# A change to a kernel

A Trainium2 kernel in raw Bass. Each change is traced through the code before it is run; then its result is given, and at the end why.

## The inputs

From the reference program:

~~~python
kernel_name = 'mk_gnn_preln_d2_gnn_r64_7dc5a7'
_drawn_inputs = setup_inputs
def setup_inputs(seed: int=0):
    np.random.seed(seed)
    _w = jnp.asarray
    def _rec_inputs():
        import jax
        import jax.numpy as jnp
        _gk = jax.random.key(seed)
        x = -0.0009044 + 1 * jax.random.normal(jax.random.fold_in(_gk, 1), (100000, 32), jnp.float32)
        src = jax.random.randint(jax.random.fold_in(_gk, 2), (50000,), 0, 100000, jnp.int32)
        dst = jax.random.randint(jax.random.fold_in(_gk, 3), (50000,), 0, 100000, jnp.int32)
        _o = jnp.argsort(dst, stable=True)
        src = src[_o]
        dst = dst[_o]
        edge_attr_32 = 0.000196303 + 1.00016 * jax.random.normal(jax.random.fold_in(_gk, 12), (50000, 32), jnp.float32)
        return (x, src, dst, edge_attr_32)
    x, src, dst, edge_attr_32 = _rec_inputs()
    def _L0_gnn_setup():
        import jax, jax.numpy as jnp
        import numpy as np
        N_NODES = 50000
        N_EDGES = 12500
        X_DIM = 32
        E_DIM = 32
        HID = 64
        OUT = 32
        key = jax.random.key(seed)
        ks = jax.random.split(key, 6)
        x = jax.random.normal(ks[0], (N_NODES, X_DIM), dtype=jnp.float32)
        edge_index = jax.random.randint(ks[1], (2, N_EDGES), 0, N_NODES, dtype=jnp.int64)
        edge_attr = jax.random.normal(ks[2], (N_EDGES, E_DIM), dtype=jnp.float32)
        in_dim = 2 * X_DIM + E_DIM
        W1 = jax.random.normal(ks[3], (in_dim, HID), dtype=jnp.float32) * (1.0 / np.sqrt(in_dim))
        b1 = jnp.zeros((HID,), dtype=jnp.float32)
        W2 = jax.random.normal(ks[4], (HID, OUT), dtype=jnp.float32) * (1.0 / np.sqrt(HID))
        b2 = jnp.zeros((OUT,), dtype=jnp.float32)
        return {'x': x, 'edge_index': edge_index, 'edge_attr': edge_attr, 'W1': W1, 'b1': b1, 'W2': W2, 'b2': b2}
    _L0_gnn_all = _L0_gnn_setup()
    _L0_gnn_in = {k: v for k, v in _L0_gnn_all.items() if k in ('W1', 'b1', 'W2', 'b2')}
    del _L0_gnn_all
    def _L1_gnn_setup():
        import jax, jax.numpy as jnp
        import numpy as np
        N_NODES = 100000
        N_EDGES = 25000
        D_FEAT = 32
        key = jax.random.key(seed)
        k1, k2, k3 = jax.random.split(key, 3)
        h = jax.random.normal(k1, (N_NODES, D_FEAT), dtype=jnp.float32)
        src = jax.random.randint(k2, (N_EDGES,), 0, N_NODES, dtype=jnp.int64)
        dst = jax.random.randint(k3, (N_EDGES,), 0, N_NODES, dtype=jnp.int64)
        return {'h': h, 'src': src, 'dst': dst}
    _L1_gnn_all = _L1_gnn_setup()
    _L1_gnn_in = {k: v for k, v in _L1_gnn_all.items() if k in ()}
    del _L1_gnn_all
    return {'x': x, 'src': src, 'dst': dst, 'edge_attr_32': edge_attr_32, 'L0_gnn_W1': _L0_gnn_in['W1'], 'L0_gnn_b1': _L0_gnn_in['b1'], 'L0_gnn_W2': _L0_gnn_in['W2'], 'L0_gnn_b2': _L0_gnn_in['b2']}
def setup_inputs(seed=0):
    import zlib
    import numpy as np
    out = dict(_drawn_inputs(seed))
    spreads = {'L0_gnn_b1': (0.0, 0.505), 'L0_gnn_b2': (0.0, 0.293)}
    factors = {}
    for name, (base, spread) in spreads.items():
        noise = np.random.default_rng([zlib.crc32(name.encode()), seed]).standard_normal(out[name].shape)
        drawn = base * np.exp(spread * noise) if base else spread * noise
        out[name] = jnp.asarray(drawn.astype(out[name].dtype))
    for name, factor in factors.items():
        out[name] = (out[name] * factor).astype(out[name].dtype)
    return out
~~~

## The kernel

This version passes the check below. Parts that the changes do not touch are left out, as marked.

~~~python
from contextlib import ExitStack
import concourse.bass as bass
from concourse import mybir
F32 = mybir.dt.float32
BF16 = mybir.dt.bfloat16
I32 = mybir.dt.int32
ALU = mybir.AluOpType
ACT = mybir.ActivationFunctionType
AX_X = mybir.AxisListType.X
P = 128
EPS = 1e-05
BIG = 3.0e38
OUTSIDE = 1 << 17
RE = 512
NB = 8
BE = NB * P
TILE = 2 * P
SHIFT = 8
HALF = 4
SLOTS = 2
def first(i):
    return isinstance(i, int) and i == 0
def used(eng, signal, count):
    if not first(count):
        eng.wait_ge(signal, count)
def gnn_kernel(nc, x, src, dst, edge_attr, W1, b1, W2, b2, out):
    N, D = x.shape
    E = src.shape[0]
    IN, HID = W1.shape
    G = 2 * -(-E // BE)
    FULL = E // RE
    TAIL = E - FULL * RE
    C = G * RE // P
    CR = RE // P
    J = C // NB
    NT = -(-N // TILE)
    W = HALF - 1
    LASTP = (N - (NT - 1) * TILE) // 2
    LT = NT - 1 - (J - 1) * NB
    STEPS = 2 * J * NB
    M = STEPS // NB
    SJ = -(-STEPS // P)
    NX = (J - 1) // 4
    FK = (E - (J - 1) * BE) // P
    RK = E - (J - 1) * BE - FK * P
    TURNS = (J + 1) // 2
# ... lines 47 to 49 left out
    masks = nc.dram_tensor("segment_masks", (G, RE), F32, kind="Internal").ap()
    ends_dram = nc.dram_tensor("chunk_ends", (G, CR), F32, kind="Internal").ap()
    steps_dram = nc.dram_tensor("merge_steps", (2, SJ * P), I32, kind="Internal").ap()
    x2 = nc.dram_tensor("x_after_layer_0", (N, D), F32, kind="Internal").ap()
    xsrc = nc.dram_tensor("x_at_src", (J, P, NB, D), F32, kind="Internal").ap()
    with ExitStack() as ctx:
        def sb(name, shape, dt=F32):
            return ctx.enter_context(nc.sbuf_tensor(name, shape, dt))
        def sem(name):
            return ctx.enter_context(nc.semaphore(name))
        def sems(name, n=SLOTS):
            return [sem(f"{name}{u}") for u in range(n)]
# ... lines 62 to 67 left out
        node_of = sb("node_of", [P, TILE], BF16)
        tile_base = sb("tile_base", [P, C])
# ... lines 70 to 73 left out
        eps_sb = sb("eps_sb", [P, 1])
# ... lines 75 to 77 left out
        dst_col = sb("dst_col", [P, C])
        SLOT_T, PREV, TILES, CHUNKS, SLOT_C, WORDS = 0, NB, NB + 4, 2 * NB + 4, 3 * NB + 4, 4 * NB + 4
        steps = sb("steps", [1, M, WORDS], I32)
        zero_bf = sb("zero_bf", [D, HALF * 2 * (D + 1)], BF16)
        flat = edges[:, :, :].rearrange("p c d -> p (c d)")
        def piece(k, dt=F32):
            v = flat[0:G, k * RE:(k + 1) * RE]
            return v if dt == F32 else v.bitcast(dt)
# ... lines 86 to 88 left out
        before = flat[:, o:o + SJ * C].rearrange("p (j c) -> p j c", c=C)
# ... lines 90 to 115 left out
        pick = sb("pick", [P, 2, HALF, 2, P])
        shared = [sb(f"shared{k}", [P, BE]) for k in range(3)]
        pick_bf = shared[2][:, :].bitcast(BF16).rearrange("p (f q h n) -> p f q h n", f=2, q=HALF, h=2)
        R2 = 2 * NB
        dc = shared[0][:, 0:R2 * D].rearrange("p (r d) -> p r d", d=D)
        dq = shared[0][:, R2 * D:2 * R2 * D].rearrange("p (r d) -> p r d", d=D)
        dy = [shared[1][:, u * R2 * D:(u + 1) * R2 * D].rearrange("p (r d) -> p r d", d=D) for u in range(2)]
        dstat = sb("dstat", [P, 4, R2])
# ... lines 124 to 139 left out
        banks = [ctx.enter_context(nc.psum_tensor(f"banks{k}", [P, BE], F32)) for k in range(3)]
        edge_bank = ctx.enter_context(nc.psum_tensor("edge_bank", [P, RE], F32))
        featT_ps, hidT_ps, msgT_ps = banks[0][0:IN, :], banks[1][0:2 * HID, 0:RE], banks[2][0:2 * D, 0:RE]
        pickT_ps = [banks[0][:, f * RE:(f + 1) * RE].bitcast(BF16) for f in range(2)]
        xdst_ps = [banks[1][:, f * RE:f * RE + HALF * D].rearrange("p (q d) -> p q d", d=D) for f in range(2)]
# ... lines 145 to 159 left out
        pick_ready, pickT_ready, pickT_copied, spread = (sems(n) for n in (
            "pick_ready", "pickT_ready", "pickT_copied", "spread"))
        added = sems("added")
        d_summed, d_centred, d_squared, d_var, d_std, d_recip, d_h, d_ready = (sem(n) for n in (
            "d_summed", "d_centred", "d_squared", "d_var", "d_std", "d_recip", "d_h", "d_ready"))
# ... lines 165 to 178 left out
        pick2_ready, sum_ready = sems("pick2_ready"), sems("sum_ready")
        added2 = sems("added2")
# ... lines 181 to 185 left out
        def pairs(eng, turn):
            turn(0, SLOTS)
            with eng.Fori(1, TURNS - 1) as i:
                turn(i, SLOTS)
            turn(TURNS - 1, 1)
        def node_rows(t, j):
            return t[j * NB * TILE:(j + 1) * NB * TILE, :].rearrange("(t p h) d -> p t h d", p=P, h=2)
# ... lines 193 to 196 left out
        attr = edge_attr[0:(J - 1) * BE, :].rearrange("(j k p) d -> j p k d", p=P, k=NB)
        def copy_nodes(eng, dram, dram4, tiles, j, done, load):
            def move(s, d):
                (eng.dma_start(s, d) if load else eng.dma_start(d, s)).then_inc(done, 16)
            if isinstance(j, int) and j == J - 1:
                move(tiles[:, 0:LT], dram[n0:n1, :].rearrange("(t p h) d -> p t h d", p=P, h=2))
                move(tiles[0:LASTP, LT], dram[n1:N, :].rearrange("(p h) d -> p h d", h=2))
            else:
                move(tiles, dram4[j])
        def rows(v):
            return v.rearrange("(g e) -> g e", e=RE)
        def one(v):
            return v.rearrange("(g e) -> g e", g=1)
        def step_words(eng, i, at, n, top=C - 1):
            row = steps[0:1, :, :].rearrange("a m w -> a (m w)")
            row = row[:, i * WORDS + at:i * WORDS + at + n] if isinstance(i, int) else row[:, bass.ds(i * WORDS + at, n)]
            _, v = nc.values_load_multi_w_load_instructions(
                row, engines=(eng.engine,), min_val=0, max_val=top,
                skip_runtime_bounds_check_because="the table was clamped to these bounds")
            return v
        @block.sync
        def _(sp):
# ... lines 219 to 228 left out
            def load_x(j):
                used(sp, x_in, 16 * j)
                if isinstance(j, int) and j == J - 1:
                    sp.wait_ge(x_pad, 1)
                sp.sem_inc(sp_held, 1)
                copy_nodes(sp, x, node_x, xn[:, J * NB - NB:J * NB] if isinstance(j, int) and j == J - 1
                           else xn[:, bass.ds(j * NB, NB)], j, x_in, True)
            def store_src(i, u):
                sp.wait_ge(gathered[u], 16 * NB * (i + 1))
                sp.sem_inc(sp_held, 1)
                sp.dma_start(xsrc[i * SLOTS + u], xs[:, u]).then_inc(xs_stored[u], 16)
            def early(i):
                for u in range(SLOTS):
                    load_x(4 * i + 2 * u)
                    load_x(4 * i + 2 * u + 1)
                    store_src(i, u)
# ... lines 245 to 252 left out
            sp.wait_ge(masks_out, 16)
            sp.wait_ge(spread[0], M)
            sp.wait_ge(spread[1], M)
            def load_edges(i, u):
                j = i * SLOTS + u
# ... lines 258 to 274 left out
            def load_penalties(b):
                used(sp, scanned, b)
                sp.sem_inc(sp_held, 1)
                for h in range(2):
                    sp.dma_start(pen_sb[h * D:(h + 1) * D, :], masks[2 * b + h].partition_broadcast(D)
                                 ).then_inc(pen_in, 16)
# ... lines 281 to 285 left out
            def load_x2(i, n):
                for u in range(n):
                    used(sp, final_ready[u], i)
                    sp.sem_inc(sp_held, 1)
                    copy_nodes(sp, x2, node_2, x2n[u].rearrange("p (t h) d -> p t h d", h=2), i * SLOTS + u,
                               x2n_in[u], True)
            pairs(sp, load_x2)
        @block.gpsimd
        def _(pool):
# ... lines 295 to 305 left out
            pool.iota(node_i.rearrange("p (h n) -> p h n", h=2), pattern=[[1, 2], [2, P]], base=0,
                      channel_multiplier=0).then_inc(iotas_ready, 1)
            def gathers(table, indices, copied, landed, free):
                pool.tensor_copy(idx_now[:, 0, :], indices[:, 0:NB]).then_inc(copied[0], 1)
                def turn(i, n):
                    for u in range(n):
# ... lines 312 to 314 left out
                        for k in range(NB):
# ... lines 316 to 323 left out
                            pool.indirect_dma_start(
                                xs[:, u, k, :], None, table,
                                bass.IndirectOffsetOnAxis(ap=idx_now[:, u, k:k + 1], axis=0)).then_inc(landed[u], 16)
                pairs(pool, turn)
            pool.wait_ge(ready, 1)
            gathers(x, src_idx, idx_copied, gathered, lambda i, u: used(pool, xs_stored[u], 16 * i))
            pool.wait_ge(dense_stored, 16 * (J + 1))
            def scatter(i, n):
                for u in range(n):
                    pool.wait_ge(x2_staged[u], i + 1)
                    pool.sem_inc(pool_held, 1)
                    for k in range(NB):
                        pool.indirect_dma_start(
                            x2, bass.IndirectOffsetOnAxis(ap=last_now[:, u, k:k + 1], axis=0),
                            row_now[:, u, k, :], None, bounds_check=N - 1, oob_is_err=False
                        ).then_inc(x2_scattered[u], 16)
            pairs(pool, scatter)
            pool.wait_ge(x2_scattered[0], 16 * NB * TURNS)
            pool.wait_ge(x2_scattered[1], 16 * NB * (TURNS - 1))
            def xs_used(i, u):
                if not first(i):
                    pool.wait_ge(centred2, i * SLOTS + u - 1)
            gathers(x2, src_idx, idx2_copied, gathered2, xs_used)
        @block.vector
        def _(dve):
            chain = [0]
            def link(ins):
                chain[0] += 1
                ins.then_inc(prep, 1)
                dve.wait_ge(prep, chain[0])
            dve.memset(w1_sb[:, :], 0.0).then_inc(weights_zero, 1)
            dve.memset(w2_sb[:, :], 0.0).then_inc(weights_zero, 1)
            dve.memset(zero[:, :], 0.0)
            dve.memset(zero_bf[:, :], 0.0)
            dve.memset(eps_sb[:, :], EPS).then_inc(prep, 1)
            dve.memset(xn[:, NT - 1:C], 0.0).then_inc(x_pad, 1)
            chain[0] += 1
            dve.wait_ge(lists_in, 9 * 16)
            dve.tensor_tensor(same_prev, dst_rows, prev_rows, ALU.is_equal).then_inc(prep, 1)
            dve.tensor_tensor(same_next, dst_rows, next_rows, ALU.is_equal).then_inc(prep, 1)
            dve.tensor_copy(src_f, src_rows).then_inc(prep, 1)
            dve.tensor_copy(dst_f, dst_rows).then_inc(prep, 1)
            chain[0] += 4
            link(dve.tensor_scalar(last_dst, dst_rows.rearrange("g (k e) -> g k e", e=P)[:, :, P - 1],
                                   float(N - 1), None, ALU.min))
            link(dve.tensor_scalar(last_tile, last_dst, SHIFT, None, ALU.arith_shift_right))
            dve.wait_ge(iotas_ready, 4)
            dve.tensor_tensor(ends, last_tile, chunk_i, ALU.add).then_inc(ends_ready, 1)
            dve.tensor_scalar(penalty, same_prev, 1.0, BIG, ALU.subtract, ALU.mult).then_inc(masks_ready, 1)
            dve.scalar_tensor_tensor(last_f, same_next, float(OUTSIDE), dst_rows,
                                     ALU.mult, ALU.add).then_inc(rows_f_ready, 1)
            dve.wait_ge(ident_ready, 1)
            dve.tensor_copy(ident_bf[:, :], ident[:, :]).then_inc(ident_bf_ready, 1)
            dve.tensor_copy(node_of[:, :], node_i)
            dve.tensor_copy(tile_base[:, :], base_i)
            link(dve.tensor_copy(step_f, step_i))
            dve.wait_ge(ends_in, 16)
            link(dve.tensor_tensor(before, ends_all.unsqueeze(1).to_broadcast([P, SJ, C]),
                                   step_f.unsqueeze(2).to_broadcast([P, SJ, C]), ALU.is_lt))
            link(dve.tensor_reduce(count, before, AX_X, ALU.add))
            link(dve.tensor_scalar(a_f, count, float(C - 1), None, ALU.min))
            link(dve.tensor_tensor(b_raw, step_f, a_f, ALU.subtract))
            link(dve.tensor_scalar(b_f, b_raw, float(NT - 1), None, ALU.min))
            dve.tensor_copy(ab_i[:, 0, :], b_f).then_inc(steps_ready, 1)
            dve.tensor_copy(ab_i[:, 1, :], a_f).then_inc(steps_ready, 1)
            for n, idx in enumerate((src_idx, dst_col, last_idx)):
                dve.wait_ge(idxT_ready, n + 1)
                dve.tensor_copy(idx[:, :].rearrange("p (g k) -> p k g", k=CR), idxT_ps[n % 2]).then_inc(idx_ready, 1)
            dve.wait_ge(masks_out, 16)
            dve.wait_ge(steps_out, 32)
            link(dve.memset(edges[:, :, :], 0.0))
            dve.memset(edges[:, :, D:D + 1], 1.0).then_inc(ready, 1)
            dve.wait_ge(steps_in, 32)
            def halves(at, n):
                return steps[0:1, :, at:at + n].rearrange("a m (f q) -> a m f q", q=HALF)
            for at, to, first_at in ((TILES, SLOT_T, PREV), (CHUNKS, SLOT_C, PREV + 2)):
                for f in range(2):
                    v = halves(at, NB)[:, :, f, :]
                    dve.tensor_tensor(halves(to, NB)[:, :, f, :], v, v[:, :, 0:1].to_broadcast([1, M, HALF]),
                                      ALU.subtract)
                    dve.tensor_copy(steps[0:1, 1:M, first_at + f:first_at + f + 1], v[:, 0:M - 1, 0:1]
                                    ).then_inc(table_ready, 1)
            dve.wait_ge(table_ready, 4)
            dve.wait_ge(ready, 1)
            dve.wait_ge(idx_ready, 3)
            def merge(i, picks, pick_done, free, sums, sums_ready, target, prev, totals, between):
                v = step_words(dve, i, PREV, 4 + 2 * NB) if not first(i) else step_words(dve, i, TILES, 2 * NB)
                tiles, chunks = v[-2 * NB:-NB], v[-NB:]
                for f in range(2):
                    used(dve, free[f], i)
                    for q in range(HALF):
                        n = f * HALF + q
                        ins = dve.tensor_scalar(picks[:, f, q].rearrange("p h n -> p (h n)"), node_of[:, :],
                                                tile_base[:, bass.ds(tiles[n], 1)], dst_col[:, bass.ds(chunks[n], 1)],
                                                ALU.add, ALU.is_equal)
                    ins.then_inc(pick_done[f], 1)
                    between(f)
                if not first(i):
                    add(i, v[prev:prev + 2], sums, sums_ready, target, totals, between)
                else:
                    between(2)
                between(3)
            def add(i, where, sums, sums_ready, target, totals, between):
                for f in range(2):
                    dve.wait_ge(sums_ready[f], i)
                    dve.wait_ge(totals[1 - f], i)
                    dve.tensor_tensor(target(where[f]), target(where[f]), sums[f], ALU.add).then_inc(totals[f], 1)
                    if f == 0:
                        between(2)
            def plain(i):
                X = (xn[:, i * NB:(i + 1) * NB] if isinstance(i, int) else xn[:, bass.ds(i * NB, NB)]
                     ).rearrange("p t h d -> p (t h) d")
                S, V, T, R = (dstat[:, n, :] for n in range(4))
                Sb, Rb = (t.unsqueeze(2).to_broadcast([P, R2, D]) for t in (S, R))
                def part(k):
                    if k == 0:
                        dve.wait_ge(x_in, 16 * (i + 1) + (16 if isinstance(i, int) and i == J - 1 else 0))
                        dve.tensor_reduce(S, X, AX_X, ALU.add).then_inc(d_summed, 1)
                    elif k == 1:
                        dve.wait_ge(d_summed, i + 1)
                        dve.scalar_tensor_tensor(dc, Sb, -1.0 / D, X, ALU.mult, ALU.add).then_inc(d_centred, 1)
                    elif k == 2:
                        dve.wait_ge(d_squared, i + 1)
                        dve.tensor_reduce(V, dq, AX_X, ALU.add).then_inc(d_var, 1)
                    else:
                        dve.wait_ge(d_std, i + 1)
                        dve.reciprocal(R, T).then_inc(d_recip, 1)
                        dve.wait_ge(d_recip, i + 1)
                        used(dve, dense_stored, 16 * i)
                        dve.scalar_tensor_tensor(dy[0], dc, 0.0, Rb, ALU.max, ALU.mult).then_inc(d_h, 1)
                        dve.wait_ge(d_h, i + 1)
                        dve.tensor_tensor(dy[0], dy[0], X, ALU.add).then_inc(d_ready, 1)
                return part
            def nothing(k):
                pass
            def at_chunk(a):
                return edges[:, bass.ds(a, HALF), 0:D]
            def spread_turn(i, dense):
                merge(i, pick_bf, pick_ready, pickT_ready, xdst_ps, spread, at_chunk, 2, added,
                      plain(i) if dense else nothing)
            dve.sem_inc(added[1], 1)
            spread_turn(0, True)
            with dve.Fori(1, J - 1) as i:
                spread_turn(i, True)
            spread_turn(J - 1, True)
            with dve.Fori(J, M) as i:
                spread_turn(i, False)
            chunks = step_words(dve, M - 1, CHUNKS, NB)
            add(M, chunks[::HALF], xdst_ps, spread, at_chunk, added, nothing)
            dve.wait_ge(added[1], M + 1)
            dve.wait_ge(d_ready, J)
            dve.wait_ge(dense_stored, 16 * (J + 1))
            dve.wait_ge(weights_in, 96)
            dve.wait_ge(spread[1], M)
            dve.memset(acc[:, C:C + W], 0.0)
            dve.memset(carry[:, :], 0.0).then_inc(carried, 1)
            def scan(b):
                dve.wait_ge(msg_ready, b + 1)
                dve.wait_ge(pen_in, 32 * (b + 1))
                dve.wait_ge(carried, b + 1)
                def half(lo, hi):
                    return dve.tensor_tensor_scan(maxT[lo:hi, :], pen_sb[lo:hi, :], msgT_ps[lo:hi, :],
                                                  carry[lo:hi, 0:1], ALU.add, ALU.max)
                half(0, D).then_inc(scanned_a, 1)
                dve.wait_ge(scanned_a, b + 1)
                dve.tensor_copy(carry[D:2 * D, :], maxT[0:D, RE - 1:RE]).then_inc(carried_b, 1)
                dve.wait_ge(carried_b, b + 1)
                half(D, 2 * D).then_inc(scanned, 1)
            def node_values(i, u):
# ... lines 493 to 496 left out
                dve.tensor_tensor(tmp.rearrange("p (h k) d -> p h k d", h=2), edge_ps.rearrange("p k h d -> p h k d"),
                                  b2_sb[:, :].unsqueeze(1).unsqueeze(1).to_broadcast([P, 2, CR, D]), ALU.add
                                  ).then_inc(biased, 1)
                dve.wait_ge(biased, b + 1)
                dve.tensor_tensor(tmp, tmp, feats[u][:, :, D:2 * D], ALU.max).then_inc(cand_ready, 1)
                used(dve, x2_scattered[u], 16 * NB * i)
                dve.wait_ge(cand_ready, b + 1)
                if isinstance(b, int):
# ... lines 505 to 509 left out
            def layer0(i, u):
                j = i * SLOTS + u
                XD = edges[:, j * NB:(j + 1) * NB, 0:D] if isinstance(j, int) else edges[:, bass.ds(j * NB, NB), 0:D]
                S, V, T, R = (st[:, n] for n in range(4))
                Sb, Rb = (t.unsqueeze(3).to_broadcast([P, 2, NB, D]) for t in (S, R))
                dve.wait_ge(xb_in[u], 16 * (i + 1))
                dve.tensor_reduce(S[:, 0], xb[:, u], AX_X, ALU.add)
                dve.tensor_reduce(S[:, 1], XD, AX_X, ALU.add).then_inc(summed, 1)
                dve.wait_ge(summed, j + 1)
                dve.scalar_tensor_tensor(cen[:, 0], Sb[:, 0], -1.0 / D, xb[:, u], ALU.mult, ALU.add
                                         ).then_inc(centred_s, 1)
                dve.scalar_tensor_tensor(cen[:, 1], Sb[:, 1], -1.0 / D, XD, ALU.mult, ALU.add).then_inc(centred_d, 1)
                dve.tensor_copy((acc[:, j * NB:(j + 1) * NB] if isinstance(j, int) else acc[:, bass.ds(j * NB, NB)]
                                 ).rearrange("p t h d -> p (t h d)"),
                                zero[:, 0:1].to_broadcast([P, R2 * (D + 1)])).then_inc(acc_zero, 1)
                dve.wait_ge(squared, j + 1)
                dve.tensor_reduce(V, sq[:, :, :, :], AX_X, ALU.add).then_inc(var_ready, 1)
                if not first(i):
                    scan(j - SLOTS)
                dve.wait_ge(std_ready, j + 1)
                dve.reciprocal(R, T).then_inc(recip_ready, 1)
                if not first(i):
                    node_values(i - 1, u)
                dve.wait_ge(recip_ready, j + 1)
                for s in range(2):
                    ins = dve.scalar_tensor_tensor(feats[u][:, :, s * D:(s + 1) * D], cen[:, s], 0.0, Rb[:, s],
                                                   ALU.max, ALU.mult)
                ins.then_inc(feats_ready, 1)
            dve.wait_ge(xs_stored[0], 16 * TURNS)
            dve.wait_ge(xs_stored[1], 16 * (TURNS - 1))
            for i in range(2):
                for u in range(SLOTS):
                    layer0(i, u)
            with dve.Fori(2, TURNS - 1) as i:
                for u in range(SLOTS):
                    layer0(i, u)
            layer0(TURNS - 1, 0)
            scan(J - 2)
            node_values(TURNS - 2, 1)
            scan(J - 1)
            node_values(TURNS - 1, 0)
            dve.wait_ge(acc_zero, J)
            def at_tile(b):
                return acc[:, bass.ds(b, HALF)].rearrange("p t h d -> p (t h d)")
            flat_sums = [s.rearrange("p q h d -> p (q h d)") for s in sum_ps]
            def sum_turn(i, between):
                merge(i, pick, pick2_ready, sum_ready, flat_sums, sum_ready, at_tile, 0, added2, between)
            def layer1(i, u):
                j = i * SLOTS + u
                X = xs[:, u]
                H = edges[:, j * NB:(j + 1) * NB, 0:D] if isinstance(j, int) else edges[:, bass.ds(j * NB, NB), 0:D]
                S, V, T, R = (st2[:, n, :] for n in range(4))
                Sb, Rb = (t.unsqueeze(2).to_broadcast([P, NB, D]) for t in (S, R))
                dve.wait_ge(gathered2[u], 16 * NB * (i + 1))
                dve.tensor_reduce(S, X, AX_X, ALU.add).then_inc(summed2, 1)
                dve.wait_ge(summed2, j + 1)
                dve.scalar_tensor_tensor(cen2, Sb, -1.0 / D, X, ALU.mult, ALU.add).then_inc(centred2, 1)
                dve.wait_ge(squared2, j + 1)
                dve.tensor_reduce(V, sq2, AX_X, ALU.add).then_inc(var2, 1)
                dve.wait_ge(std2, j + 1)
                dve.reciprocal(R, T).then_inc(recip2, 1)
                dve.wait_ge(recip2, j + 1)
                dve.scalar_tensor_tensor(H, cen2, 0.0, Rb, ALU.max, ALU.mult).then_inc(h2_ready, 1)
                sum_turn(j, nothing)
            dve.sem_inc(added2[1], 1)
            pairs(dve, lambda i, n: [layer1(i, u) for u in range(n)])
            with dve.Fori(J, M) as i:
                sum_turn(i, nothing)
            tiles = step_words(dve, M - 1, TILES, NB)
            add(M, tiles[::HALF], flat_sums, sum_ready, at_tile, added2, nothing)
            dve.wait_ge(added2[1], M + 1)
            def result(i, n):
                for u in range(n):
                    j = i * SLOTS + u
                    A = (acc[:, j * NB:(j + 1) * NB] if isinstance(j, int) else acc[:, bass.ds(j * NB, NB)]
                         ).rearrange("p t h d -> p (t h) d")
                    deg, rdeg = dstat[:, 0, :], dstat[:, 1, :]
                    dve.tensor_scalar(deg.unsqueeze(2), A[:, :, D:D + 1], 1.0, None, ALU.max).then_inc(deg_ready, 1)
                    dve.wait_ge(deg_ready, j + 1)
                    dve.reciprocal(rdeg, deg).then_inc(rdeg_ready, 1)
                    dve.wait_ge(rdeg_ready, j + 1)
                    used(dve, out_stored[u], 16 * i)
                    dve.tensor_tensor(dy[u], A[:, :, 0:D], rdeg.unsqueeze(2).to_broadcast([P, R2, D]), ALU.mult
                                      ).then_inc(mean_ready, 1)
                    dve.wait_ge(mean_ready, j + 1)
                    dve.wait_ge(x2n_in[u], 16 * (i + 1) + (16 if n == 1 else 0))
                    dve.tensor_tensor(dy[u], dy[u], x2n[u], ALU.add).then_inc(final_ready[u], 1)
            pairs(dve, result)
        @block.scalar
        def _(act):
# ... lines 600 to 611 left out
            act.wait_ge(steps_ready, 2)
            with nc.allow_non_contiguous_dma(reason="a table of 1,792 words"):
                for w in range(2):
                    act.dma_start(steps_dram[w].rearrange("(j p) -> p j", p=P), ab_i[:, w, :]).then_inc(steps_out, 16)
            act.wait_ge(steps_out, 32)
            for w in range(2):
                at = TILES if w == 0 else CHUNKS
                act.dma_start(steps[0:1, :, at:at + NB],
                              steps_dram[w:w + 1, 0:STEPS].rearrange("a (m r) -> a m r", r=NB)).then_inc(steps_in, 16)
            act.wait_ge(weights_in, 96)
            def spread_turn(i, dense):
                for f in range(2):
                    act.wait_ge(pickT_ready[f], i + 1)
                    used(act, spread[f], i)
                    act.activation(pick[:, f].rearrange("p q h n -> p (q h n)"), pickT_ps[f], ACT.Copy
                                   ).then_inc(pickT_copied[f], 1)
                    if dense and f == 0:
                        act.wait_ge(d_centred, i + 1)
                        act.activation(dq, dc, ACT.Square, scale=D ** -0.5).then_inc(d_squared, 1)
                if dense:
                    act.wait_ge(d_var, i + 1)
                    act.activation(dstat[:, 2, :], dstat[:, 1, :], ACT.Sqrt, bias=eps_sb[:, 0:1]).then_inc(d_std, 1)
                    act.wait_ge(d_ready, i + 1)
                    copy_nodes(act, x2, node_2, dy[0].rearrange("p (t h) d -> p t h d", h=2), i, dense_stored, False)
            spread_turn(0, True)
            with act.Fori(1, J - 1) as i:
                spread_turn(i, True)
            spread_turn(J - 1, True)
            with act.Fori(J, M) as i:
                spread_turn(i, False)
            def layer0(i, u):
                j = i * SLOTS + u
                act.wait_ge(centred_s, j + 1)
                act.activation(sq[:, 0], cen[:, 0], ACT.Square, scale=D ** -0.5)
                act.wait_ge(centred_d, j + 1)
                act.activation(sq[:, 1], cen[:, 1], ACT.Square, scale=D ** -0.5).then_inc(squared, 1)
                act.wait_ge(var_ready, j + 1)
                act.activation(st[:, 2], st[:, 1], ACT.Sqrt, bias=eps_sb[:, 0:1]).then_inc(std_ready, 1)
                if not first(j):
                    hidden(j - 1)
                act.wait_ge(featT_ready, j + 1)
                act.activation(featT, featT_ps, ACT.Copy).then_inc(featT_copied, 1)
            def hidden(b):
                act.wait_ge(hidden_ready, b + 1)
                used(act, msg_ready, b)
                act.activation(hidT, hidT_ps, ACT.Relu, bias=b1_sb[:, 0:1]).then_inc(hidden_copied, 1)
            pairs(act, lambda i, n: [layer0(i, u) for u in range(n)])
            hidden(J - 1)
            def layer1(i, u):
                j = i * SLOTS + u
                act.wait_ge(centred2, j + 1)
                act.activation(sq2, cen2, ACT.Square, scale=D ** -0.5).then_inc(squared2, 1)
                act.wait_ge(var2, j + 1)
                act.activation(st2[:, 2, :], st2[:, 1, :], ACT.Sqrt, bias=eps_sb[:, 0:1]).then_inc(std2, 1)
            pairs(act, lambda i, n: [layer1(i, u) for u in range(n)])
            def store(i, n):
                for u in range(n):
                    act.wait_ge(final_ready[u], i + 1)
                    copy_nodes(act, out, node_o, dy[u].rearrange("p (t h) d -> p t h d", h=2), i * SLOTS + u,
                               out_stored[u], False)
            pairs(act, store)
            act.wait_ge(out_stored[0], 16 * (TURNS + 1))
            act.wait_ge(out_stored[1], 16 * (TURNS - 1))
        @block.tensor
        def _(pe):
            pe.wait_ge(ident_ready, 1)
            pe.wait_ge(prep, 5)
            pe.wait_ge(rows_f_ready, 1)
            for n, rows_f in enumerate((src_f, dst_f, last_f)):
                if n >= 2:
                    pe.wait_ge(idx_ready, n - 1)
                for k in range(CR):
                    ins = pe.transpose(idxT_ps[n % 2][:, k, :], rows_f[:, k * P:(k + 1) * P], ident[0:G, 0:G])
                ins.then_inc(idxT_ready, 1)
            pe.wait_ge(ident_bf_ready, 1)
            pe.wait_ge(table_ready, 4)
            def spread_turn(i, dense):
                tiles = step_words(pe, i, TILES, NB)
                slots = step_words(pe, i, SLOT_C, NB, HALF - 1)
                for f in range(2):
                    pe.wait_ge(pick_ready[f], i + 1)
                    used(pe, pickT_copied[f], i)
                    pe.sem_inc(pe_held, 1)
                    for q in range(HALF):
                        for h in range(2):
                            n = q * 2 + h
                            ins = pe.transpose(pickT_ps[f][:, n * P:(n + 1) * P], pick_bf[:, f, q, h, :],
                                               ident_bf[:, :])
                    ins.then_inc(pickT_ready[f], 1)
                if dense:
                    pe.wait_ge(d_summed, i + 1)
                for f in range(2):
                    pe.wait_ge(pickT_copied[f], i + 1)
                    if f:
                        pe.wait_ge(added[1], i + 1)
                    else:
                        used(pe, added[0], i)
                    pe.matmul(xdst_ps[f].rearrange("p q d -> p (q d)"), zero_bf[:, 0:P], zero_bf[:, 0:HALF * D],
                              start=True, stop=True)
                    for q in range(HALF):
                        for h in range(2):
                            n = f * HALF + q
                            ins = pe.matmul(xdst_ps[f][:, bass.ds(slots[n], 1), :].rearrange("p q d -> p (q d)"),
                                            pick[:, f, q, h, :],
                                            xn[:, bass.ds(tiles[f * HALF + q], 1), h, :
                                               ].rearrange("p t d -> p (t d)"),
                                            start=False, stop=True, skip_group_check=True)
                    ins.then_inc(spread[f], 1)
            spread_turn(0, True)
            with pe.Fori(1, J) as i:
                spread_turn(i, True)
            with pe.Fori(J, M) as i:
                spread_turn(i, False)
            pe.wait_ge(weights_in, 96)
            def messages(b):
                pe.wait_ge(hidden_copied, b + 1)
                pe.matmul(msgT_ps, w2_sb[:, :], hidT, start=True, stop=True).then_inc(msg_ready, 1)
            def segmax(b):
                pe.wait_ge(scanned, b + 1)
                used(pe, cand_ready, b)
                pe.sem_inc(pe_held, 1)
                for k in range(CR):
                    ins = pe.transpose(edge_ps[:, k].rearrange("p h d -> p (h d)"), maxT[:, k * P:(k + 1) * P],
                                       ident[0:2 * D, 0:2 * D])
                ins.then_inc(segmax_ready, 1)
            def layer0(i, u):
                j = i * SLOTS + u
                pe.wait_ge(feats_ready, j + 1)
                pe.wait_ge(attr_in[u], 16 * (i + 1) + (16 if isinstance(j, int) and j == J - 1 else 0))
                used(pe, featT_copied, j)
                pe.sem_inc(pe_held, 1)
                for k in range(NB):
                    ins = pe.transpose(featT_ps[:, k * P:(k + 1) * P], feats[u][:, k, :], ident[:, :])
                ins.then_inc(featT_ready, 1)
                if not first(j):
                    messages(j - 1)
                pe.wait_ge(featT_copied, j + 1)
                pe.matmul(hidT_ps, w1_sb[:, HID:3 * HID], featT[:, 0:RE], start=True, stop=False)
                if not first(j):
                    segmax(j - 1)
                pe.matmul(hidT_ps, w1_sb[:, 0:2 * HID], featT[:, RE:BE], start=False, stop=True
                          ).then_inc(hidden_ready, 1)
            pairs(pe, lambda i, n: [layer0(i, u) for u in range(n)])
            messages(J - 1)
            segmax(J - 1)
            pe.wait_ge(cand_ready, J)
            def sum_turn(i, fresh):
                slots = step_words(pe, i, SLOT_T, NB, HALF - 1)
                chunks = step_words(pe, i, CHUNKS, NB)
                if fresh:
                    pe.wait_ge(h2_ready, i + 1)
                for f in range(2):
                    pe.wait_ge(pick2_ready[f], i + 1)
                    if f:
                        pe.wait_ge(added2[1], i + 1)
                    else:
                        used(pe, added2[0], i)
                    pe.matmul(sum_ps[f].rearrange("p q h d -> p (q h d)"), zero_bf[:, 0:P], zero_bf[:, :],
                              start=True, stop=True)
                    for q in range(HALF):
                        for h in range(2):
                            n = f * HALF + q
                            ins = pe.matmul(sum_ps[f][:, bass.ds(slots[n], 1), h, :].rearrange("p q d -> p (q d)"),
                                            pick[:, f, q, h, :],
                                            edges[:, bass.ds(chunks[f * HALF + q], 1), :].rearrange("p c d -> p (c d)"),
                                            start=False, stop=True, skip_group_check=True)
                    ins.then_inc(sum_ready[f], 1)
            sum_turn(0, True)
            with pe.Fori(1, J) as i:
# ... lines 781 to 783 left out
_INS = ['x', 'src', 'dst', 'edge_attr_32', 'L0_gnn_W1', 'L0_gnn_b1', 'L0_gnn_W2', 'L0_gnn_b2']
def kernel(**inputs):
# ... lines 786 to 790 left out
    for name in _INS:
        a = np.ascontiguousarray(inputs[name])
        arrays[f"in_{name}"] = a
        args.append(nc.dram_tensor(f"in_{name}", a.shape, mybir.dt.from_np(a.dtype), kind="ExternalInput").ap())
    out = nc.dram_tensor("out", inputs["x"].shape, F32, kind="ExternalOutput").ap()
# ... lines 796 to 799 left out
~~~

## The check

Each version is built for the chip and then run in the instruction-level simulator with its race detector on. The run must end, and the outputs must be finite and agree with the reference within bounds. A version can fail by a data race, a semaphore race, a deadlock, NaN or inf, wrong values, a read of memory that it has not written, or a refusal by the build. The simulator fills memory that was never written with NaN and refuses most reads of bytes that still belong to an earlier tile.

## Change 1, to the kernel above

~~~diff
--- before.py
+++ after.py
@@ -396,40 +396,27 @@
             dve.wait_ge(steps_in, 32)
             def halves(at, n):
                 return steps[0:1, :, at:at + n].rearrange("a m (f q) -> a m f q", q=HALF)
-            for at, to, first_at in ((TILES, SLOT_T, PREV), (CHUNKS, SLOT_C, PREV + 2)):
+            for at, to, first_at, lag in ((TILES, SLOT_T, PREV, 1), (CHUNKS, SLOT_C, PREV + 2, 2)):
                 for f in range(2):
                     v = halves(at, NB)[:, :, f, :]
                     dve.tensor_tensor(halves(to, NB)[:, :, f, :], v, v[:, :, 0:1].to_broadcast([1, M, HALF]),
                                       ALU.subtract)
-                    dve.tensor_copy(steps[0:1, 1:M, first_at + f:first_at + f + 1], v[:, 0:M - 1, 0:1]
+                    dve.tensor_copy(steps[0:1, lag:M, first_at + f:first_at + f + 1], v[:, 0:M - lag, 0:1]
                                     ).then_inc(table_ready, 1)
             dve.wait_ge(table_ready, 4)
             dve.wait_ge(ready, 1)
             dve.wait_ge(idx_ready, 3)
-            def merge(i, picks, pick_done, free, sums, sums_ready, target, prev, totals, between):
-                v = step_words(dve, i, PREV, 4 + 2 * NB) if not first(i) else step_words(dve, i, TILES, 2 * NB)
-                tiles, chunks = v[-2 * NB:-NB], v[-NB:]
-                for f in range(2):
-                    used(dve, free[f], i)
-                    for q in range(HALF):
-                        n = f * HALF + q
-                        ins = dve.tensor_scalar(picks[:, f, q].rearrange("p h n -> p (h n)"), node_of[:, :],
-                                                tile_base[:, bass.ds(tiles[n], 1)], dst_col[:, bass.ds(chunks[n], 1)],
-                                                ALU.add, ALU.is_equal)
-                    ins.then_inc(pick_done[f], 1)
-                    between(f)
-                if not first(i):
-                    add(i, v[prev:prev + 2], sums, sums_ready, target, totals, between)
-                else:
-                    between(2)
-                between(3)
-            def add(i, where, sums, sums_ready, target, totals, between):
-                for f in range(2):
-                    dve.wait_ge(sums_ready[f], i)
-                    dve.wait_ge(totals[1 - f], i)
-                    dve.tensor_tensor(target(where[f]), target(where[f]), sums[f], ALU.add).then_inc(totals[f], 1)
-                    if f == 0:
-                        between(2)
+            def step_picks(f, picks, tiles, chunks, done):
+                for q in range(HALF):
+                    n = f * HALF + q
+                    ins = dve.tensor_scalar(picks[:, f, q].rearrange("p h n -> p (h n)"), node_of[:, :],
+                                            tile_base[:, bass.ds(tiles[n], 1)], dst_col[:, bass.ds(chunks[n], 1)],
+                                            ALU.add, ALU.is_equal)
+                ins.then_inc(done[f], 1)
+            def add(t, f, where, sums, sums_ready, target, totals):
+                dve.wait_ge(sums_ready[f], t)
+                dve.wait_ge(totals[1 - f], t)
+                dve.tensor_tensor(target(where), target(where), sums[f], ALU.add).then_inc(totals[f], 1)
             def plain(i):
                 X = (xn[:, i * NB:(i + 1) * NB] if isinstance(i, int) else xn[:, bass.ds(i * NB, NB)]
                      ).rearrange("p t h d -> p (t h) d")
@@ -454,22 +441,35 @@
                         dve.wait_ge(d_h, i + 1)
                         dve.tensor_tensor(dy[0], dy[0], X, ALU.add).then_inc(d_ready, 1)
                 return part
-            def nothing(k):
-                pass
             def at_chunk(a):
                 return edges[:, bass.ds(a, HALF), 0:D]
             def spread_turn(i, dense):
-                merge(i, pick_bf, pick_ready, pickT_ready, xdst_ps, spread, at_chunk, 2, added,
-                      plain(i) if dense else nothing)
+                v = step_words(dve, i, PREV + 2, 2 + 2 * NB)
+                for f in range(2):
+                    used(dve, pickT_ready[f], i)
+                    step_picks(f, pick_bf, v[2:2 + NB], v[2 + NB:], pick_ready)
+                part = plain(i) if dense else None
+                if dense:
+                    part(0)
+                    part(1)
+                if not isinstance(i, int) or i >= 2:
+                    for f in range(2):
+                        add(i - 1, f, v[f], xdst_ps, spread, at_chunk, added)
+                if dense:
+                    part(2)
+                    part(3)
             dve.sem_inc(added[1], 1)
             spread_turn(0, True)
-            with dve.Fori(1, J - 1) as i:
+            spread_turn(1, True)
+            with dve.Fori(2, J - 1) as i:
                 spread_turn(i, True)
             spread_turn(J - 1, True)
             with dve.Fori(J, M) as i:
                 spread_turn(i, False)
-            chunks = step_words(dve, M - 1, CHUNKS, NB)
-            add(M, chunks[::HALF], xdst_ps, spread, at_chunk, added, nothing)
+            for t in (M - 1, M):
+                where = step_words(dve, t - 1, CHUNKS, NB)[::HALF]
+                for f in range(2):
+                    add(t, f, where[f], xdst_ps, spread, at_chunk, added)
             dve.wait_ge(added[1], M + 1)
             dve.wait_ge(d_ready, J)
             dve.wait_ge(dense_stored, 16 * (J + 1))
@@ -552,8 +552,12 @@
             def at_tile(b):
                 return acc[:, bass.ds(b, HALF)].rearrange("p t h d -> p (t h d)")
             flat_sums = [s.rearrange("p q h d -> p (q h d)") for s in sum_ps]
-            def sum_turn(i, between):
-                merge(i, pick, pick2_ready, sum_ready, flat_sums, sum_ready, at_tile, 0, added2, between)
+            def sum_turn(i):
+                v = step_words(dve, i, PREV, 4 + 2 * NB)
+                for f in range(2):
+                    if not first(i):
+                        add(i, f, v[f], flat_sums, sum_ready, at_tile, added2)
+                    step_picks(f, pick, v[4:4 + NB], v[4 + NB:], pick2_ready)
             def layer1(i, u):
                 j = i * SLOTS + u
                 X = xs[:, u]
@@ -570,13 +574,14 @@
                 dve.reciprocal(R, T).then_inc(recip2, 1)
                 dve.wait_ge(recip2, j + 1)
                 dve.scalar_tensor_tensor(H, cen2, 0.0, Rb, ALU.max, ALU.mult).then_inc(h2_ready, 1)
-                sum_turn(j, nothing)
+                sum_turn(j)
             dve.sem_inc(added2[1], 1)
             pairs(dve, lambda i, n: [layer1(i, u) for u in range(n)])
             with dve.Fori(J, M) as i:
-                sum_turn(i, nothing)
-            tiles = step_words(dve, M - 1, TILES, NB)
-            add(M, tiles[::HALF], flat_sums, sum_ready, at_tile, added2, nothing)
+                sum_turn(i)
+            where = step_words(dve, M - 1, TILES, NB)[::HALF]
+            for f in range(2):
+                add(M, f, where[f], flat_sums, sum_ready, at_tile, added2)
             dve.wait_ge(added2[1], M + 1)
             def result(i, n):
                 for u in range(n):
@@ -620,17 +625,17 @@
                               steps_dram[w:w + 1, 0:STEPS].rearrange("a (m r) -> a m r", r=NB)).then_inc(steps_in, 16)
             act.wait_ge(weights_in, 96)
             def spread_turn(i, dense):
+                if dense:
+                    act.wait_ge(d_centred, i + 1)
+                    act.activation(dq, dc, ACT.Square, scale=D ** -0.5).then_inc(d_squared, 1)
+                    act.wait_ge(d_var, i + 1)
+                    act.activation(dstat[:, 2, :], dstat[:, 1, :], ACT.Sqrt, bias=eps_sb[:, 0:1]).then_inc(d_std, 1)
                 for f in range(2):
                     act.wait_ge(pickT_ready[f], i + 1)
                     used(act, spread[f], i)
                     act.activation(pick[:, f].rearrange("p q h n -> p (q h n)"), pickT_ps[f], ACT.Copy
                                    ).then_inc(pickT_copied[f], 1)
-                    if dense and f == 0:
-                        act.wait_ge(d_centred, i + 1)
-                        act.activation(dq, dc, ACT.Square, scale=D ** -0.5).then_inc(d_squared, 1)
                 if dense:
-                    act.wait_ge(d_var, i + 1)
-                    act.activation(dstat[:, 2, :], dstat[:, 1, :], ACT.Sqrt, bias=eps_sb[:, 0:1]).then_inc(d_std, 1)
                     act.wait_ge(d_ready, i + 1)
                     copy_nodes(act, x2, node_2, dy[0].rearrange("p (t h) d -> p t h d", h=2), i, dense_stored, False)
             spread_turn(0, True)
@@ -685,9 +690,7 @@
                 ins.then_inc(idxT_ready, 1)
             pe.wait_ge(ident_bf_ready, 1)
             pe.wait_ge(table_ready, 4)
-            def spread_turn(i, dense):
-                tiles = step_words(pe, i, TILES, NB)
-                slots = step_words(pe, i, SLOT_C, NB, HALF - 1)
+            def transposes(i):
                 for f in range(2):
                     pe.wait_ge(pick_ready[f], i + 1)
                     used(pe, pickT_copied[f], i)
@@ -698,14 +701,17 @@
                             ins = pe.transpose(pickT_ps[f][:, n * P:(n + 1) * P], pick_bf[:, f, q, h, :],
                                                ident_bf[:, :])
                     ins.then_inc(pickT_ready[f], 1)
+            def spread_rows(t, dense):
+                tiles = step_words(pe, t, TILES, NB)
+                slots = step_words(pe, t, SLOT_C, NB, HALF - 1)
                 if dense:
-                    pe.wait_ge(d_summed, i + 1)
+                    pe.wait_ge(d_summed, t + 1)
                 for f in range(2):
-                    pe.wait_ge(pickT_copied[f], i + 1)
+                    pe.wait_ge(pickT_copied[f], t + 1)
                     if f:
-                        pe.wait_ge(added[1], i + 1)
+                        pe.wait_ge(added[1], t + 1)
                     else:
-                        used(pe, added[0], i)
+                        used(pe, added[0], t)
                     pe.matmul(xdst_ps[f].rearrange("p q d -> p (q d)"), zero_bf[:, 0:P], zero_bf[:, 0:HALF * D],
                               start=True, stop=True)
                     for q in range(HALF):
@@ -717,11 +723,16 @@
                                                ].rearrange("p t d -> p (t d)"),
                                             start=False, stop=True, skip_group_check=True)
                     ins.then_inc(spread[f], 1)
-            spread_turn(0, True)
-            with pe.Fori(1, J) as i:
+            def spread_turn(i, dense):
+                transposes(i)
+                spread_rows(i - 1, dense)
+            transposes(0)
+            spread_turn(1, True)
+            with pe.Fori(2, J + 1) as i:
                 spread_turn(i, True)
-            with pe.Fori(J, M) as i:
+            with pe.Fori(J + 1, M) as i:
                 spread_turn(i, False)
+            spread_rows(M - 1, False)
             pe.wait_ge(weights_in, 96)
             def messages(b):
                 pe.wait_ge(hidden_copied, b + 1)
~~~

### Trace

1. The hunks in order.
 - Table hunk: the chunk "previous" words 10 and 11 of `steps` are filled from two rows back (`lag` 2). The tile words 8 and 9 keep lag 1.
 - `merge` is split into `step_picks` and a per-half `add`.
 - Vector `spread_turn`: loads from `PREV + 2`, writes both halves of picks, then parts 0 and 1, then `add(i - 1)`, then parts 2 and 3. The tail adds for t = M-1 and M.
 - Vector `sum_turn`: loads from `PREV` on every turn and alternates add and picks.
 - Scalar `spread_turn`: Square and Sqrt move ahead of the two PSUM copies.
 - Tensor: `transposes(i)` is followed by `spread_rows(i - 1)`, with an epilogue `spread_rows(M - 1)`.

2. Constants: J = 49, G = 98, C = 392, NT = 391, STEPS = 784, M = 98, TURNS = 25. The words of a row are SLOT_T 0-7, PREV 8-11, TILES 12-19, CHUNKS 20-27, SLOT_C 28-35, WORDS = 36.

3. Table copy shapes. With lag 2 the destination is `steps[0:1, 2:98, 10+f:11+f]`, [1,96,1], and the source `v[:, 0:96, 0:1]` is [1,96,1]. They are equal. There are still four `table_ready` increments against `wait_ge(table_ready, 4)`.

4. Do the word indices match? The spread load takes 2+16 words from 10: v[0:2] are words 10-11, v[2:10] TILES, v[10:18] CHUNKS. The sum load takes 20 words from 8: v[0:2] are the previous tiles, v[4:12] TILES, v[12:20] CHUNKS. Spread turn i executes `add(i - 1, ...)`, which consumes rows of step i-2, and word 10+f of row i is the chunk start of row i-2. Sum turn i executes `add(i, ...)`, which consumes step i-1, and word 8+f is the tile start of row i-1. Both address the right windows.

5. Are all those words written when they are read? Spread turn 0 reads words 10 and 11 of row 0, and spread turn 1 reads them in row 1. The copy starts at row 2. `sum_turn(0)` reads words 8-11 of row 0, and `sum_turn(1)` reads words 10-11 of row 1. The DMAs from `steps_dram` fill only words 12-27. The old code guarded row 0 with `if not first(i) else step_words(dve, i, TILES, 2 * NB)`, and that guard is gone. No printed line writes these words. Omitted lines of the gpsimd and scalar blocks are not visible.

6. What do the unwritten words feed? In spread turns 0 and 1, `if not isinstance(i, int) or i >= 2` skips the add, so v[0:2] go unused. In `sum_turn(0)`, `if not first(i)` skips the add. In `sum_turn(1)` only v[0] and v[1] are used, words 8 and 9 of row 1, written from row 0. Words 10-11 are never used by the sum. So fill bits enter int32 registers that address nothing, and the load asks for no runtime bounds check. NaN fill read as an integer is a finite number. Only a checker that tests register loads for written bytes would refuse. This stays open as a risk.

7. Spread start. Vector does `sem_inc(added[1], 1)`, picks 0, parts 0-3. Tensor does transposes(0), which raises pickT_ready to 1. Vector turn 1 waits pickT_ready >= 1 and writes picks 1. Tensor transposes(1) needs pick_ready >= 2 and pickT_copied >= 1, then rows(0): copied >= 1, d_summed >= 1, no wait on added[0], and added[1] >= 1 from the initial increment. Vector turn 2 executes add(1): spread[0] >= 1 and added[1] >= 1 raise added[0] to 1; spread[1] >= 1 and added[0] >= 1 raise added[1] to 2. Tensor rows(1) then needs added[0] >= 1 and added[1] >= 2. All are met.

8. Middle trip, i = 20. Picks 20 need pickT_ready >= 20, from transposes(19), which needs copied >= 19 from scalar turn 18. Add(19) needs spread >= 19, from rows(18), issued after transposes(19). Rows(18) needs copied >= 19, added[0] >= 18 and added[1] >= 19, from add(18) in vector turn 19. Nothing points forward.

9. Can the moved scalar waits close a cycle? Scalar turn 20 waits `d_centred` 21, given before add(19), then `d_var` 21, given after add(19) and after `d_squared` 21. Add(19) needs only scalar turn 18's copies through rows(18). Scalar copies of turn 20 wait spread[f] >= 20, from rows(19), which needs transposes(20), copied >= 20 (scalar turn 19) and add(19). Vector part 3 waits `d_std` 21, now issued before the copies. `dense_stored` 16*20 comes from scalar turn 19, after `d_ready` 20. No cycle.

10. Last trips. Vector turn 97 adds t = 96; the tail adds 97 with row 96 and 98 with row 97. added[1] = 1 + 98 = 99, matching `wait_ge(added[1], M + 1)`. Tensor has transposes 0, 1, 2..49, 50..97 and rows 0, 1..48, 49..96, 97. The dense rows are 0..48, matching 49 `d_summed` increments. Each sequence gives 98.

11. Buffer reuse in the spread. Rewriting `pick_bf` half f at turn i waits pickT_ready[f] >= i. Rewriting `pickT_ps[f]` waits copied >= i. Rewriting `pick[:, f]` waits spread[f] >= i, so rows(i-1) have read it. Rewriting `xdst_ps[f]` by rows(t) waits added[f] >= t, or t+1 - 1 counting the initial increment for f = 1: add(t,f) has finished. The two `xdst_ps` halves are 512 fp32 columns apart, so they occupy separate 2 KiB banks, as do the two `pickT_ps` halves. As the Trainium skill's PSUM page asks, cross-engine accesses are guarded by bank. The zeroing `start=True` matmul clears its own bank only, and transposes go to other banks in between, so the accumulation group is intact.

12. Statistics buffers. `dc` is rewritten by part 1 of i+1 after `d_h` and after Square through `d_std`. `dq` is rewritten by scalar after waiting `d_var` of the previous turn. V is rewritten after `d_std`. T is rewritten after a later `d_centred`, issued behind the waited `d_recip`. Same-engine reads after writes keep their waits (`d_summed`, `d_recip`, `d_h`), which the VectorE page requires.

13. Is `xn` loaded for delayed rows? Step t names tiles up to 8t+7; `d_summed >= t + 1` follows `x_in` for block t. The wait moves with t. Later writes over this region wait `spread[0], M` and `spread[1], M`.

14. Sum phase. The removed `used(dve, free[f], i)` guarded `pick[:, f]`; `add` now waits `sums_ready[f] >= i` before `step_picks(f)`. At i = 0 the earlier `spread[1] >= M` covers the spread's readers. Turn 1: sum_ready[0] >= 1, added2[1] >= 1, picks; then sum_ready[1] >= 1 and added2[0] >= 1. Tensor turn 1 f = 0 needs pick2_ready[0] >= 2 and added2[0] >= 1; f = 1 needs added2[1] >= 2, given before the picks of f = 1. The last add makes added2[1] 99. It closes.

15. Operands: engines and dtypes are those already used. Counts such as `i - 1` have the form of the existing `node_values(i - 1, u)`. No storage is added.

16. Weighing: ordering, counts and indices all close. The riskiest new access is the register load of unwritten PREV words in rows 0 and 1. Their values are discarded by the `i >= 2` and `first(i)` guards, so NaN filling cannot reach an output. If register loads are tested for written bytes, the first spread load would fail as G. The forecast is a pass, with that read the main doubt.

Verdict before the run: it passes the check (chance of passing: 66 in 100).

### Result

The version read memory that it had not written, or went out of bounds.

~~~text
RuntimeError: Attempt to read data for sbuf tensor steps (id: 21) accessed memory that's partially uninitialized
~~~

## Trying a fix

Step 5 found it. The message's `steps` (id 21) is partially uninitialized because `lag` 2 and the unguarded loads expose words 10-11 of rows 0-1 and 8-9 of row 0. One memset of both rows, finished before the table copies, covers the spread and sum loads.

~~~diff
--- before.py
+++ after.py
@@ -397,4 +397,5 @@
             def halves(at, n):
                 return steps[0:1, :, at:at + n].rearrange("a m (f q) -> a m f q", q=HALF)
+            link(dve.memset(steps[0:1, 0:2, PREV:PREV + 4], 0))
             for at, to, first_at, lag in ((TILES, SLOT_T, PREV, 1), (CHUNKS, SLOT_C, PREV + 2, 2)):
                 for f in range(2):
~~~

Words 8-11 of rows 0 and 1 become zero, within the table's bounds. `link` waits for the memset before the copies replace words 8-9 of row 1, so the writes stay ordered. The DMA words start at 12 and are untouched. `prep` gains one counted increment, and its printed waits are for at least a count. Doubts are the integer memset and a fault hidden in the reordered turns; their waits close when recounted. Chance of passing: 88 in 100.

The patched version passed the check.

The run confirms that writing words 8 to 11 of rows 0 and 1 satisfies the check; it was not run on a chip. The patch makes the reads defined and otherwise quiets the check, since the guards discard those values. It keeps all of change 1 and adds one Vector wait. Another place is the loads: spread turns 0 and 1 and `sum_turn(0)` could start at `TILES`, with `sum_turn(1)` loading only words 8 and 9 besides.

## Why change 1 failed

The rule comes from the check's text: for a register load such as this one, memory must be written before it is read, whether or not the value is used. Before the change, `first(i)` loaded only `TILES, 2 * NB`, and the lag of 1 filled row 1. By the code, a chip would load stale bits that address nothing, so only the checker objects.

The trace in hindsight. Step 5 reached the cause: "No printed line writes these words." Step 6 then set it aside with "Only a checker that tests register loads for written bytes would refuse", and step 16 forecast a pass because "Their values are discarded". The check lists "a read of memory that it has not written" as a failure, with no exception for unused values.

The counts in steps 7 to 10 and 14 recount correctly: 98 transposes, 98 row steps, and `added[1]` ending at 99. The patched version passed with that order untouched, so no second fault stood behind the first.

To carry over. When a change merges a first-trip load into the general one or lengthens a table's lag, list the words each early trip loads and find the write of each. Under this check, a guard that discards the value does not excuse the read.
